# Phase B pipeline: eight-slot layer-input ring, input add three tiles ahead, high split moved to the end of the scalar step, unroll raised to eight

A Trainium2 kernel in raw Bass, reviewed for correctness before it was run.

## The reference

~~~python
import numpy as np
import jax
import jax.numpy as jnp
def _softmax(x, axis=-1):
    return jax.nn.softmax(x, axis=axis)
def _gelu(x):
    return jax.nn.gelu(x, approximate=True)
def _silu(x):
    return jax.nn.silu(x)
def _sigmoid(x):
    return jax.nn.sigmoid(x)
def _layernorm(x, axis=-1, eps=1e-5):
    m = jnp.mean(x, axis=axis, keepdims=True)
    v = jnp.var(x, axis=axis, keepdims=True)
    return (x - m) / jnp.sqrt(v + eps)
def _scatter_add(tgt, idx, src, axis=0):
    return tgt.at[idx].add(src)
def _segment_sum(src, seg, n):
    return jax.ops.segment_sum(src, seg, n)
kernel_name = 'mk_conv_seq_d4_conv_nchw16_8d143f'
def setup_inputs(seed: int = 0):
    np.random.seed(seed)
    _w = jnp.asarray
    def _rec_inputs():
        import jax
        import jax.numpy as jnp
        _gk = jax.random.key(seed)
        x = -7.109e-05 + 0.9999 * jax.random.normal(jax.random.fold_in(_gk, 1), (8, 16, 512, 512), jnp.float32)
        return x
    x = _rec_inputs()
    def _L0_conv_setup():
        import jax, jax.numpy as jnp
        import numpy as np
        def _conv2d_same(x, w, b):
            y = jax.lax.conv_general_dilated(x, w, window_strides=(1, 1), padding=((1, 1), (1, 1)), dimension_numbers=('NCHW', 'OIHW', 'NCHW'))
            return y + b[None, :, None, None]
        key = jax.random.key(seed)
        ks = jax.random.split(key, 5)
        B, C, H, W = (16, 16, 512, 512)
        K = 3
        bound = float(np.sqrt(1.0 / (C * K * K)))
        x = jax.random.normal(ks[0], (B, C, H, W), dtype=jnp.float32)
        w1 = jax.random.uniform(ks[1], (C, C, K, K), minval=-bound, maxval=bound, dtype=jnp.float32)
        b1 = jax.random.uniform(ks[2], (C,), minval=-bound, maxval=bound, dtype=jnp.float32)
        w2 = jax.random.uniform(ks[3], (C, C, K, K), minval=-bound, maxval=bound, dtype=jnp.float32)
        b2 = jax.random.uniform(ks[4], (C,), minval=-bound, maxval=bound, dtype=jnp.float32)
        return {'x': x, 'w1': w1, 'b1': b1, 'w2': w2, 'b2': b2}
    _L0_conv_all = _L0_conv_setup()
    _L0_conv_in = {k: v for k, v in _L0_conv_all.items() if k in ('w1', 'b1', 'w2', 'b2', )}
    del _L0_conv_all
    def _L1_conv_setup():
        import jax, jax.numpy as jnp
        import numpy as np
        def _conv2d_same(x, w, b):
            y = jax.lax.conv_general_dilated(x, w, window_strides=(1, 1), padding=((1, 1), (1, 1)), dimension_numbers=('NCHW', 'OIHW', 'NCHW'))
            return y + b[None, :, None, None]
        key = jax.random.key(seed)
        ks = jax.random.split(key, 5)
        B, C, H, W = (16, 16, 512, 512)
        K = 3
        bound = float(np.sqrt(1.0 / (C * K * K)))
        x = jax.random.normal(ks[0], (B, C, H, W), dtype=jnp.float32)
        w1 = jax.random.uniform(ks[1], (C, C, K, K), minval=-bound, maxval=bound, dtype=jnp.float32)
        b1 = jax.random.uniform(ks[2], (C,), minval=-bound, maxval=bound, dtype=jnp.float32)
        w2 = jax.random.uniform(ks[3], (C, C, K, K), minval=-bound, maxval=bound, dtype=jnp.float32)
        b2 = jax.random.uniform(ks[4], (C,), minval=-bound, maxval=bound, dtype=jnp.float32)
        return {'x': x, 'w1': w1, 'b1': b1, 'w2': w2, 'b2': b2}
    _L1_conv_all = _L1_conv_setup()
    _L1_conv_in = {k: v for k, v in _L1_conv_all.items() if k in ('w1', 'b1', 'w2', 'b2', )}
    del _L1_conv_all
    def _L2_conv_setup():
        import jax, jax.numpy as jnp
        import numpy as np
        WL = 8
        LOSS_TH = 10.0
        BIT = 8
        def _round(x):
            return jnp.round(x)
        def part_quant1(x, mx, bitwidth, en=1):
            if en == 1:
                lsb = 2.0 ** (_round(jnp.log2(mx / 2.0 ** (bitwidth - 1))) + 1.0)
            else:
                lsb = 2.0 ** (_round(jnp.log2(mx / 2.0 ** bitwidth)) + 1.0)
            return _round(x / lsb) * lsb
        key = jax.random.key(seed)
        x = jax.random.normal(key, (1, 16, 1024, 1024), dtype=jnp.float32)
        return {'x': x}
    _L2_conv_all = _L2_conv_setup()
    _L2_conv_in = {k: v for k, v in _L2_conv_all.items() if k in ()}
    del _L2_conv_all
    def _L3_conv_setup():
        import jax, jax.numpy as jnp
        import numpy as np
        def _conv2d_same(x, w, b):
            y = jax.lax.conv_general_dilated(x, w, window_strides=(1, 1), padding=((1, 1), (1, 1)), dimension_numbers=('NCHW', 'OIHW', 'NCHW'))
            return y + b[None, :, None, None]
        key = jax.random.key(seed)
        ks = jax.random.split(key, 5)
        B, C, H, W = (16, 16, 512, 512)
        K = 3
        bound = float(np.sqrt(1.0 / (C * K * K)))
        x = jax.random.normal(ks[0], (B, C, H, W), dtype=jnp.float32)
        w1 = jax.random.uniform(ks[1], (C, C, K, K), minval=-bound, maxval=bound, dtype=jnp.float32)
        b1 = jax.random.uniform(ks[2], (C,), minval=-bound, maxval=bound, dtype=jnp.float32)
        w2 = jax.random.uniform(ks[3], (C, C, K, K), minval=-bound, maxval=bound, dtype=jnp.float32)
        b2 = jax.random.uniform(ks[4], (C,), minval=-bound, maxval=bound, dtype=jnp.float32)
        return {'x': x, 'w1': w1, 'b1': b1, 'w2': w2, 'b2': b2}
    _L3_conv_all = _L3_conv_setup()
    _L3_conv_in = {k: v for k, v in _L3_conv_all.items() if k in ('w1', 'b1', 'w2', 'b2', )}
    del _L3_conv_all
    return {
        "x": x,
        "L0_conv_w1": _L0_conv_in["w1"],
        "L0_conv_b1": _L0_conv_in["b1"],
        "L0_conv_w2": _L0_conv_in["w2"],
        "L0_conv_b2": _L0_conv_in["b2"],
        "L1_conv_w1": _L1_conv_in["w1"],
        "L1_conv_b1": _L1_conv_in["b1"],
        "L1_conv_w2": _L1_conv_in["w2"],
        "L1_conv_b2": _L1_conv_in["b2"],
        "L3_conv_w1": _L3_conv_in["w1"],
        "L3_conv_b1": _L3_conv_in["b1"],
        "L3_conv_w2": _L3_conv_in["w2"],
        "L3_conv_b2": _L3_conv_in["b2"],
    }
def reference(x, L0_conv_w1, L0_conv_b1, L0_conv_w2, L0_conv_b2, L1_conv_w1, L1_conv_b1, L1_conv_w2, L1_conv_b2, L3_conv_w1, L3_conv_b1, L3_conv_w2, L3_conv_b2):
    import jax
    import jax.numpy as jnp
    def _L0_conv_ref(x, w1, b1, w2, b2):
        import jax, jax.numpy as jnp
        import numpy as np
        def _conv2d_same(x, w, b):
            y = jax.lax.conv_general_dilated(x, w, window_strides=(1, 1), padding=((1, 1), (1, 1)), dimension_numbers=('NCHW', 'OIHW', 'NCHW'))
            return y + b[None, :, None, None]
        out = _conv2d_same(x, w1, b1)
        out = jax.nn.relu(out)
        out = _conv2d_same(out, w2, b2)
        return out + x
    def _L1_conv_ref(x, w1, b1, w2, b2):
        import jax, jax.numpy as jnp
        import numpy as np
        def _conv2d_same(x, w, b):
            y = jax.lax.conv_general_dilated(x, w, window_strides=(1, 1), padding=((1, 1), (1, 1)), dimension_numbers=('NCHW', 'OIHW', 'NCHW'))
            return y + b[None, :, None, None]
        out = _conv2d_same(x, w1, b1)
        out = jax.nn.relu(out)
        out = _conv2d_same(out, w2, b2)
        return out + x
    def _L2_conv_ref(x):
        import jax, jax.numpy as jnp
        import numpy as np
        WL = 8
        LOSS_TH = 10.0
        BIT = 8
        def _round(x):
            return jnp.round(x)
        def part_quant1(x, mx, bitwidth, en=1):
            if en == 1:
                lsb = 2.0 ** (_round(jnp.log2(mx / 2.0 ** (bitwidth - 1))) + 1.0)
            else:
                lsb = 2.0 ** (_round(jnp.log2(mx / 2.0 ** bitwidth)) + 1.0)
            return _round(x / lsb) * lsb
        B, N, H, W = x.shape
        wl = WL
        Wb, Hb = (W // wl, H // wl)
        x_left = jnp.pad(x[..., :W - 1], ((0, 0), (0, 0), (0, 0), (1, 0)))
        xc = x - x_left
        In_max = jnp.abs(xc).max()
        x1 = part_quant1(xc, In_max, BIT, en=1)
        b = x1.reshape(B, N, H, Wb, wl).transpose(0, 1, 3, 2, 4)
        c = b.reshape(B, N, Wb, Hb, wl, wl).transpose(0, 2, 3, 1, 4, 5)
        d = c.reshape(B, Wb, Hb, N, wl * wl).transpose(0, 1, 2, 4, 3)[0]
        d1 = jnp.swapaxes(d, -1, -2)
        a1 = d1[:, :, 0:1, :]
        a2 = d1[:, :, 1:2, :]
        a3 = jnp.ones_like(a1)
        a_base = jnp.concatenate([a1, a2, a3], axis=2)
        flat = ((a1.max(-1) - a1.min(-1)).squeeze(-1) < 1e-06) & ((a2.max(-1) - a2.min(-1)).squeeze(-1) < 1e-06)
        ATA = jnp.einsum('whik,whjk->whij', a_base, a_base)
        det = jnp.linalg.det(ATA)
        eye3 = jnp.eye(3, dtype=x.dtype)
        ATA = jnp.where((det == 0)[..., None, None], eye3, ATA)
        ATA_inv = jnp.linalg.inv(ATA)
        base = ATA_inv @ a_base
        p = base @ d
        r = jnp.swapaxes(a_base, -1, -2) @ p
        r1 = part_quant1(jnp.swapaxes(r, -1, -2), In_max, BIT, en=1)
        loss_sum = ((d1 - r1) ** 2).sum(-1)
        rr = jnp.where((loss_sum <= LOSS_TH)[..., None], r1, d1)
        rr = jnp.where(flat[:, :, None, None], d1, rr)
        rr = rr.reshape(Wb, Hb, N, wl, wl).transpose(2, 1, 3, 0, 4).reshape(N, H, W)[None]
        return rr + x_left
    def _L3_conv_ref(x, w1, b1, w2, b2):
        import jax, jax.numpy as jnp
        import numpy as np
        def _conv2d_same(x, w, b):
            y = jax.lax.conv_general_dilated(x, w, window_strides=(1, 1), padding=((1, 1), (1, 1)), dimension_numbers=('NCHW', 'OIHW', 'NCHW'))
            return y + b[None, :, None, None]
        out = _conv2d_same(x, w1, b1)
        out = jax.nn.relu(out)
        out = _conv2d_same(out, w2, b2)
        return out + x
    def _gn(v, G=8, eps=1e-5):
        B_, C_, H_, W_ = v.shape
        g = v.reshape(B_, G, C_ // G, H_, W_)
        m = jnp.mean(g, axis=(2, 3, 4), keepdims=True)
        s = jnp.var(g, axis=(2, 3, 4), keepdims=True)
        return ((g - m) / jnp.sqrt(s + eps)).reshape(v.shape)
    def _ln_c(v, eps=1e-6):
        m = jnp.mean(v, axis=1, keepdims=True)
        s = jnp.var(v, axis=1, keepdims=True)
        return (v - m) / jnp.sqrt(s + eps)
    def _ln_t(v, eps=1e-5):
        m = jnp.mean(v, axis=-1, keepdims=True)
        s = jnp.var(v, axis=-1, keepdims=True)
        return (v - m) / jnp.sqrt(s + eps)
    def _to_tokens(v):
        B_, C_, H_, W_ = v.shape
        return v.reshape(B_, C_, H_ * W_).transpose(0, 2, 1)
    def _from_tokens(t, like):
        B_, C_, H_, W_ = like.shape
        return t.transpose(0, 2, 1).reshape(B_, C_, H_, W_)
    x = _L0_conv_ref(x, L0_conv_w1, L0_conv_b1, L0_conv_w2, L0_conv_b2)
    x = _L1_conv_ref(x, L1_conv_w1, L1_conv_b1, L1_conv_w2, L1_conv_b2)
    x = _L2_conv_ref(x)
    x = _L3_conv_ref(x, L3_conv_w1, L3_conv_b1, L3_conv_w2, L3_conv_b2)
    return x
_drawn_inputs = setup_inputs
def setup_inputs(seed=0):
    import zlib
    import numpy as np
    out = dict(_drawn_inputs(seed))
    spreads = {}
    factors = {'L1_conv_b1': 2.671, 'L3_conv_b1': 6.046}
    for name, (base, spread) in spreads.items():
        noise = np.random.default_rng([zlib.crc32(name.encode()), seed]).standard_normal(out[name].shape)
        drawn = base * np.exp(spread * noise) if base else spread * noise
        out[name] = jnp.asarray(drawn.astype(out[name].dtype))
    for name, factor in factors.items():
        out[name] = (out[name] * factor).astype(out[name].dtype)
    return out
~~~

## The kernel before

This version passed the check below.

Parts that the change does not touch are left out, as marked.

~~~python
import numpy as np
import concourse.bass as bass
from concourse import mybir
from contextlib import ExitStack
F32 = mybir.dt.float32
F32R = mybir.dt.float32r
I32 = mybir.dt.int32
ALU = mybir.AluOpType
ACT = mybir.ActivationFunctionType
AX = mybir.AxisListType
C, H, W = 16, 512, 512
ROWS = 6
TILES = -(-(H + 1) // ROWS)
PAIR = 2 * C
LEAD = 2
BLK = 8
LOSS_TH = 10.0
FLAT_TH = 1e-6
MAGIC = 1.5 * 2.0**23
QUAD_X = (2, 3, 0, 1)
QUAD_Y = (3, 0, 1, 2)
QUAD_H = (0, 1, 2, 3)
CONVS_A = [(QUAD_X, QUAD_H), (QUAD_H, QUAD_Y), (QUAD_Y, QUAD_H), (QUAD_H, QUAD_H)]
CONVS_B = [(QUAD_Y, QUAD_H), (QUAD_H, QUAD_H)]
N_CONV = len(CONVS_A) + len(CONVS_B)
UA = 8
UB = 4
def steps_a(images):
    return images * TILES + UA
def steps_b(images):
    return images * TILES + UB
def build_phase_a(nc, x, bands_d, bias_d, mask_d, x2, consts, gmax):
    images = x.shape[0]
    n_tiles = images * TILES
    n_steps = steps_a(images)
    hi_w, lo_w, bias_t = consts
    XR, YR = 4, 8
    with ExitStack() as ctx:
        def sb(name, shape, dt=F32):
            return ctx.enter_context(nc.sbuf_tensor(name, shape, dt))
        def sem(name):
            return ctx.enter_context(nc.semaphore(name))
        w_raw = sb("w_raw", [128, N_CONV, 3, 128])
        mask = sb("mask", [128, 4, n_steps])
        mbias = sb("mbias", [128, 4, n_steps])
        zeros = sb("zeros", [128, W + 1])
        xw = sb("xw", [128, XR, W])
        yw = sb("yw", [128, YR, W])
        hw = {k: sb(f"hw{k}", [128, 2, W]) for k in (1, 3)}
        tw = {k: sb(f"tw{k}", [128, 2, W]) for k in (1, 3)}
        hi = [sb(f"hi{k}", [128, 2, W + 2], F32R) for k in range(4)]
        lo = [sb(f"lo{k}", [128, 2, W + 2], F32R) for k in range(4)]
        ow = sb("ow", [128, 2, W + 1])
        dw = sb("dw", [128, 2, W])
        tile_max = sb("tile_max", [128, UA])
        acc = sb("acc", [128, UA])
        ps = [ctx.enter_context(nc.psum_tensor(f"ps{k}", [128, 2, W], F32)) for k in range(4)]
        params_in = sem("params_in")
        zeroed = sem("zeroed")
        w_split = sem("w_split")
        x_in = [sem(f"x_in{r}") for r in range(XR)]
        edge_zeroed = sem("edge_zeroed")
        lead_stored = sem("lead_stored")
        conv_done = [sem(f"conv_done{k}") for k in range(4)]
        hi_ready = [sem(f"hi_ready{k}") for k in range(4)]
        lo_ready = [sem(f"lo_ready{k}") for k in range(4)]
        h_filled = {k: sem(f"h_filled{k}") for k in (1, 3)}
        t_ready = {k: sem(f"t_ready{k}") for k in (1, 3)}
        y_main = sem("y_main")
        y_pair = sem("y_pair")
        o_ready = sem("o_ready")
        o_stored = [sem(f"o_stored{r}") for r in range(2)]
        d_ready = sem("d_ready")
        tile_max_ready = sem("tile_max_ready")
        acc_done = sem("acc_done")
        max_ready = sem("max_ready")
        block = ctx.enter_context(nc.Block())
        N_ZERO = 13
        def steps(eng, step):
            for s in range(UA):
                step(s, s, lambda d, r, s=s: (s + d) // r)
            with eng.Fori(0, n_steps // UA - 1) as i:
                for j in range(UA, 2 * UA):
                    step(UA * i + j, j, lambda d, r, j=j: UA // r * i + (j + d) // r)
        @block.sync
        def _(sp):
            sp.dma_start(w_raw[:, :, :, :], bands_d).then_inc(params_in, 16)
            sp.dma_start(bias_t[:, :], bias_d).then_inc(params_in, 16)
            sp.dma_start(mask[:, :, :], mask_d[:, 0:4, 0:n_steps]).then_inc(params_in, 16)
            sp.wait_ge(zeroed, N_ZERO)
            sp.dma_start(x2[0:LEAD * C, :], zeros[0:LEAD * C, :]).then_inc(lead_stored, 16)
            def rows(b, h, k):
                return x[b, :, bass.ds(h, k), :].rearrange("c h w -> h c w")
            def load(n, slot, b, t, edge=None):
                sp.wait_ge(y_main, n + 1)
                top, low = xw[64:128, slot, :], xw[0:64, slot, :]
                if edge == "first":
                    sp.dma_start(top, zeros[64:128, 0:W]).then_inc(x_in[slot], 16)
                else:
                    sp.dma_start(top, rows(b, ROWS * t - 4, 4)).then_inc(x_in[slot], 16)
                if edge == "last":
                    sp.dma_start(xw[32:64, slot, :], zeros[32:64, 0:W]).then_inc(edge_zeroed, 16)
                    sp.wait_ge(edge_zeroed, 16 * (b + 1))
                    sp.dma_start(xw[0:32, slot, :], rows(b, ROWS * t, 2)).then_inc(x_in[slot], 16)
                else:
                    sp.dma_start(low, rows(b, ROWS * t, 4)).then_inc(x_in[slot], 16)
            with sp.Fori(0, images // 2) as u:
                for v in range(2):
# ... lines 109 to 115 left out
                    load(n0 + last, (first + last) % XR, b, last, "last")
            for n in range(n_tiles, n_steps + 1):
                load(n, n % XR, 0, 1)
            sp.wait_ge(lead_stored, 16)
        @block.gpsimd
        def _(pool):
# ... lines 122 to 126 left out
            def step(s, at, _):
                if at >= 7:
                    n = s - 7
                    pool.wait_ge(o_ready, n + 1)
                    if at >= 8:
                        pool.wait_ge(tile_max_ready, n)
# ... lines 133 to 141 left out
        def _(pe):
            pe.wait_ge(w_split, 2)
            def step(s, at, _):
                for k in range(4):
# ... lines 146 to 155 left out
                    for kw in range(3):
# ... lines 157 to 159 left out
                        last = pe.matmul(out, lo_w[:, k, kw, :], h, start=False, stop=kw == 2)
                    last.then_inc(conv_done[k], 1)
            steps(pe, step)
        @block.scalar
        def _(act):
            act.wait_ge(params_in, 48)
            nc.scalar.activation(hi_w[:, :, :, :], w_raw[:, :, :, :], ACT.Copy).then_inc(w_split, 1)
            def split_x(n, r, slot, rounds):
                act.wait_ge(x_in[slot], 32 * (rounds + 1))
                nc.scalar.activation(hi[0][:, r, 1:W + 1], xw[:, slot, :], ACT.Copy) \
                    .then_inc(hi_ready[0], 1)
            def relu_rows(k, n, at, s_pair):
# ... lines 172 to 175 left out
                if at >= 2:
                    act.wait_ge(lo_ready[k], n - 1)
                act.wait_ge(conv_done[k - 1], n + 1)
                nc.scalar.activation(hw[k][:, r, :], ps[k - 1][:, r, :], ACT.Relu, scale=m, bias=b) \
                    .then_inc(h_filled[k], 1)
# ... lines 181 to 183 left out
            def affine_rows(k, n, at):
                r = at % 2
                act.wait_ge(conv_done[k], n + 1)
                if at >= 2:
                    if k == 1:
                        act.wait_ge(y_main, n - 1 + XR)
                    else:
                        act.wait_ge(o_ready, n - 1)
                nc.scalar.activation(tw[k][:, r, :], ps[k][:, r, :], ACT.Identity,
                                     scale=mask[:, k, bass.ds(n, 1)],
                                     bias=mbias[:, k, bass.ds(n, 1)]).then_inc(t_ready[k], 1)
            act.wait_ge(zeroed, N_ZERO)
            split_x(0, 0, 0, 0)
            def step(s, at, quot):
                if at >= 1:
                    act.wait_ge(conv_done[0], s)
                split_x(s + 1, (at + 1) % 2, (at + 1) % XR, quot(1, XR))
                relu_rows(1, s, at, None)
                if at >= 2:
                    affine_rows(1, s - 2, at - 2)
                if at >= 3:
                    n, r = s - 3, (at - 3) % YR
                    act.wait_ge(y_main, n + 2 + XR)
                    nc.scalar.activation(yw[64:96, r, :], yw[96:128, (r + 1) % YR, :], ACT.Copy) \
                        .then_inc(y_pair, 1)
                if at >= 4:
# ... lines 210 to 212 left out
                if at >= 7:
                    n = s - 7
                    act.wait_ge(o_ready, n + 1)
                    act.dma_start(x2[bass.ds((ROWS * n + LEAD) * C, ROWS * C), :],
                                  ow[0:96, (at - 7) % 2, :]).then_inc(o_stored[(at - 7) % 2], 16)
            act.wait_ge(w_split, 4)
            steps(act, step)
            stored = n_steps - 7
            act.wait_ge(o_stored[0], 16 * ((stored + 1) // 2))
            act.wait_ge(o_stored[1], 16 * (stored // 2))
        @block.vector
        def _(dve):
            for k in range(4):
                nc.vector.memset(hi[k][:, :, :].bitcast(F32), 0.0).then_inc(zeroed, 1)
                nc.vector.memset(lo[k][:, :, :].bitcast(F32), 0.0).then_inc(zeroed, 1)
            dve.wait_ge(params_in, 48)
            dve.wait_ge(w_split, 1)
            nc.vector.tensor_tensor(lo_w[:, :, :, :], w_raw[:, :, :, :],
                                    hi_w[:, :, :, :].bitcast(F32), ALU.subtract).then_inc(w_split, 1)
            for k in range(4):
                last = nc.vector.tensor_scalar(mbias[:, k, :], mask[:, k, :], bias_t[:, k:k + 1], None,
                                               ALU.mult)
                if k % 2:
                    last.then_inc(w_split, 1)
            dve.wait_ge(zeroed, N_ZERO)
            nc.vector.sem_inc(y_main, XR)
            def low_part(k, n, r, window):
                dve.wait_ge(hi_ready[k], n + 1)
                nc.vector.tensor_tensor(lo[k][:, r, 1:W + 1], window,
                                        hi[k][:, r, 1:W + 1].bitcast(F32), ALU.subtract) \
                    .then_inc(lo_ready[k], 1)
            def split(k, n, at, window, filled, count):
                r = at % 2
                dve.wait_ge(filled, count)
                if at >= 2:
                    dve.wait_ge(conv_done[k], n - 1)
                nc.vector.tensor_copy(hi[k][:, r, 1:W + 1], window).then_inc(hi_ready[k], 1)
                low_part(k, n, r, window)
            low_part(0, 0, 0, xw[:, 0, :])
            def step(s, at, quot):
                low_part(0, s + 1, (at + 1) % 2, xw[:, (at + 1) % XR, :])
                if at >= 1:
                    n = s - 1
                    split(1, n, at - 1, hw[1][:, (at - 1) % 2, :], h_filled[1], 2 * n + 3)
                if at >= 2:
                    n, r = s - 2, at % 2
                    dve.wait_ge(t_ready[1], n + 1)
                    nc.vector.tensor_tensor(yw[:, (at - 2) % YR, :], tw[1][:, r, :],
                                            xw[:, (at - 2) % XR, :], ALU.add).then_inc(y_main, 1)
                if at >= 3:
                    n = s - 3
                    split(2, n, at - 3, yw[:, (at - 3) % YR, :], y_pair, n + 1)
                if at >= 5:
                    n = s - 5
                    split(3, n, at - 5, hw[3][:, (at - 5) % 2, :], h_filled[3], 2 * n + 3)
                if at >= 6:
                    n, r = s - 6, at % 2
                    dve.wait_ge(t_ready[3], n + 1)
                    if at >= 8:
                        dve.wait_ge(o_stored[r], 16 * quot(-6, 2))
                        dve.wait_ge(d_ready, n - 1)
                    nc.vector.tensor_tensor(ow[0:96, r, 1:W + 1], tw[3][0:96, r, :],
                                            yw[0:96, (at - 6) % YR, :], ALU.add).then_inc(o_ready, 1)
                if at >= 8:
                    n = s - 8
                    dve.wait_ge(d_ready, n + 1)
                    nc.vector.tensor_reduce(tile_max[0:96, at % UA:at % UA + 1], dw[0:96, at % 2, :],
                                            AX.X, ALU.max, apply_absolute_value=True) \
                        .then_inc(tile_max_ready, 1)
                    dve.wait_ge(tile_max_ready, n + 1)
                    a = acc[0:96, at % UA:at % UA + 1]
                    nc.vector.tensor_tensor(a, a, tile_max[0:96, at % UA:at % UA + 1],
                                            ALU.max).then_inc(acc_done, 1)
            steps(dve, step)
            dve.wait_ge(acc_done, n_steps - 8)
            nc.vector.tensor_reduce(gmax[:, 0:1], acc[:, :], AX.X, ALU.max).then_inc(max_ready, 1)
            dve.wait_ge(max_ready, 2)
def build_phase_q(nc, x2, rr, gmax):
    HB = H // BLK
    HALF = W // 2
    WC = 32
    NB = WC // BLK
    CB = C * NB
    NCH = HALF // WC
    RC = BLK * C
    NPX = float(BLK * BLK)
    with ExitStack() as ctx:
        def sb(name, shape, dt=F32):
            return ctx.enter_context(nc.sbuf_tensor(name, shape, dt))
        def sem(name):
            return ctx.enter_context(nc.semaphore(name))
# ... lines 304 to 306 left out
        prod = [sb(f"prod{a}", [128, RC, WC]) for a in range(2)]
        fit = sb("fit_q", [128, 2, RC, WC])
        miss = sb("miss", [128, RC, WC])
        mom = sb("mom", [128, 3, C, NB])
# ... lines 311 to 323 left out
        sums = [ctx.enter_context(nc.psum_tensor(f"sum{k}", [128, BLK, CB], F32)) for k in range(4)]
# ... lines 325 to 343 left out
        N_READY = 10
# ... lines 345 to 365 left out
        def _(sp):
# ... lines 367 to 384 left out
            def store(n, r):
                sp.wait_ge(kept, n + 1)
                for half in range(2):
                    sp.dma_start(dst[:, :, bass.ds(WC * n + HALF * half, WC)],
                                 fit[HB * half:HB * (half + 1), r, :, :]).then_inc(r_stored[r], 16)
            chunks(sp, step)
            store(NCH - 1, 1)
# ... lines 392 to 395 left out
        def _(act):
# ... lines 397 to 414 left out
            def step(n, r, edge):
# ... lines 416 to 421 left out
                act.wait_ge(fit_ready, n + 1)
                affine(fit[:, r, :, :], inv, magic).then_inc(fit_scaled, 1)
                act.wait_ge(fit_scaled, n + 1)
                affine(fit[:, r, :, :], lsb, magic_lsb).then_inc(fit_rounded, 1)
            chunks(act, step)
            square(NCH - 1)
        @block.tensor
        def _(pe):
# ... lines 430 to 450 left out
            sum_loss(NCH - 1)
        @block.vector
        def _(dve):
            v = nc.vector
            v.tensor_scalar(q[:, 0:1], gmax[:, 1:2], float(2.0**0.5), None, ALU.mult).then_inc(ready, 1)
            v.memset(magic, MAGIC).then_inc(ready, 1)
# ... lines 457 to 488 left out
            def products(n, r, later):
# ... lines 490 to 492 left out
                D = rows(d[:, r, :, :].bitcast(F32))
# ... lines 494 to 497 left out
            def misses(n, r):
                dve.wait_ge(fit_rounded, n + 1)
                v.tensor_tensor(miss[:, :, :], d[:, r, :, :].bitcast(F32), fit[:, r, :, :],
                                ALU.subtract).then_inc(miss_ready, 1)
            def flatness(r):
# ... lines 503 to 517 left out
            def coefficients(n, r):
                dve.wait_ge(summed, 3 * n + 3)
                for a in range(3):
                    v.tensor_reduce(mom[:, a, :, :].rearrange("p c b -> p (c b)"),
                                    sums[a][:, :, :].rearrange("p r n -> p n r"), AX.X, ALU.add) \
                        .then_inc(chain, 1)
                count[0] += 3
# ... lines 525 to 528 left out
                ts(sm(1), sm(1), NPX, ALU.mult)
                for x_, y_, z_, op in ((s12, s2, s1, ALU.add), (s1, s12, s2, ALU.add),
                                       (s1, s22, s1, ALU.subtract), (s11, s2, s2, ALU.subtract)):
                    tt(sm(2), x_, y_, ALU.mult)
# ... lines 533 to 538 left out
                for k, (x_, y_, s_) in enumerate(((s1, s1, s11), (s1, s2, s12), (s2, s2, s22))):
                    tt(sm(3 + k), x_, y_, ALU.mult)
                    then(v.scalar_tensor_tensor(sm(3 + k), sm(3 + k), -1.0 / NPX, s_, ALU.mult, ALU.add))
                c11, c12, c22 = sm(3), sm(4), sm(5)
                tt(sm(6), c11, c22, ALU.mult)
                tt(sm(7), c12, c12, ALU.mult)
                tt(sm(6), sm(6), sm(7), ALU.subtract)
                ts(sm(7), sm(6), 0.0, ALU.is_equal)
                tt(sm(6), sm(6), sm(7), ALU.add)
                then(v.reciprocal(sm(6), sm(6)))
                g3 = mom[:, 2, :, :]
                for a, s_ in enumerate((s1, s2)):
                    tt(tmp[:, :, :], g3, over_c(s_), ALU.mult)
                    then(v.scalar_tensor_tensor(cen[:, a, :, :], tmp[:, :, :], -1.0 / NPX,
                                                mom[:, a, :, :], ALU.mult, ALU.add))
                for a, own in enumerate((c22, c11)):
                    tt(coef[:, a, :, :], cen[:, a, :, :], over_c(own), ALU.mult)
                    tt(tmp[:, :, :], cen[:, 1 - a, :, :], over_c(c12), ALU.mult)
                    tt(coef[:, a, :, :], coef[:, a, :, :], tmp[:, :, :], ALU.subtract)
                    tt(coef[:, a, :, :], coef[:, a, :, :], over_c(sm(6)), ALU.mult)
                tt(tmp[:, :, :], coef[:, 0, :, :], over_c(s1), ALU.mult)
                tt(coef[:, 2, :, :], g3, tmp[:, :, :], ALU.subtract)
                tt(tmp[:, :, :], coef[:, 1, :, :], over_c(s2), ALU.mult)
                tt(coef[:, 2, :, :], coef[:, 2, :, :], tmp[:, :, :], ALU.subtract)
                ts(coef[:, 2, :, :], coef[:, 2, :, :], 1.0 / NPX, ALU.mult)
                tt(keep[:, :, :], mom[:, 2, :, :], mom[:, 2, :, :], ALU.is_equal)
                tt(keep[:, :, :], keep[:, :, :], over_c(sm(1)), ALU.mult)
                for a in range(3):
                    then(v.copy_predicated(coef[:, a, :, :], keep[:, :, :].bitcast(I32), mom[:, a, :, :]))
            def select(n, r):
                dve.wait_ge(loss_summed, n + 1)
                then(v.tensor_reduce(loss[:, :, :].rearrange("p c b -> p (c b)"),
                                     sums[3][:, :, :].rearrange("p r n -> p n r"), AX.X, ALU.add))
                ts(loss[:, :, :], loss[:, :, :], LOSS_TH, ALU.is_le)
                ts(loss[:, :, :], loss[:, :, :], -1.0, ALU.mult, 1.0, ALU.add)
                tt(loss[:, :, :], loss[:, :, :], over_c(flat[:, r:r + 1, :]), ALU.max)
                v.copy_predicated(cells(fit[:, r, :, :]), by_block(loss[:, :, :].bitcast(I32)),
                                  cells(d[:, r, :, :].bitcast(F32))).then_inc(kept, 1)
                dve.wait_ge(kept, n + 1)
            def fits(n, r, later):
                if later:
                    dve.wait_ge(r_stored[r], 16 * (n + r))
                D = rows(d[:, r, :, :].bitcast(F32))
                for out, a in ((fit[:, r, :, :], 0), (prod[0][:, :, :], 1)):
                    for k in range(BLK):
                        shape = [128, C, NB, BLK]
                        base = D[:, k, a:a + 1, :].rearrange("p c (b k) -> p c b k", k=BLK)
                        o = rows(out)[:, k, :, :].rearrange("p c (b k) -> p c b k", k=BLK)
                        p = coef[:, a, :, :].rearrange("p c (b k) -> p c b k", k=1)
                        v.tensor_tensor(o, base.broadcast_to(shape), p.broadcast_to(shape), ALU.mult) \
                            .then_inc(chain, 1)
                count[0] += 2 * BLK
                dve.wait_ge(chain, count[0])
                f = fit[:, r, :, :]
                tt(f, f, prod[0][:, :, :], ALU.add)
                v.tensor_tensor(cells(f), cells(f), by_block(coef[:, 2, :, :]), ALU.add) \
                    .then_inc(fit_ready, 1)
            def step(n, r, edge):
                count[0] = 0
                products(n, r, edge != "first")
                if edge != "first":
                    misses(n - 1, 1 - r)
                flatness(r)
                coefficients(n, r)
                if edge != "first":
                    select(n - 1, 1 - r)
                fits(n, r, edge != "first")
                dve.sem_clear(chain)
            v.sem_inc(r_stored[1], 32)
            chunks(dve, step)
            count[0] = 0
            misses(NCH - 1, 1)
            select(NCH - 1, 1)
def build_phase_b(nc, x2, rr, mask_d, out, consts):
    images = out.shape[0]
    n_tiles = images * TILES
    n_steps = steps_b(images)
    hi_w, lo_w, bias_t = consts
    XR = 4
    K0 = len(CONVS_A)
    with ExitStack() as ctx:
        def sb(name, shape, dt=F32):
            return ctx.enter_context(nc.sbuf_tensor(name, shape, dt))
        def sem(name):
            return ctx.enter_context(nc.semaphore(name))
        mask = sb("mask_b", [128, n_steps])
        mbias = sb("mbias_b", [128, n_steps])
        left = sb("left", [128, XR, W])
        fit = sb("fit", [128, XR, W])
        xw = sb("xw_b", [128, XR, W])
        hw = sb("hw_b", [128, 2, W])
        hi = [sb(f"hi_b{k}", [128, 2, W + 2], F32R) for k in range(2)]
        lo = [sb(f"lo_b{k}", [128, 2, W + 2], F32R) for k in range(2)]
        ow = sb("ow_b", [128, 2, W])
        ps = [ctx.enter_context(nc.psum_tensor(f"ps_b{k}", [128, 2, W], F32)) for k in range(2)]
        params_in = sem("params_in_b")
        ready = sem("ready_b")
        tile_in = [sem(f"tile_in{r}") for r in range(XR)]
        x_ready = sem("x_ready_b")
        conv_done = [sem(f"conv_done_b{k}") for k in range(2)]
        hi_ready = [sem(f"hi_ready_b{k}") for k in range(2)]
        lo_ready = [sem(f"lo_ready_b{k}") for k in range(2)]
        h_filled = sem("h_filled_b")
        o_ready = sem("o_ready_b")
        o_stored = [sem(f"o_stored_b{r}") for r in range(2)]
        block = ctx.enter_context(nc.Block())
        N_READY = 6
        def steps(eng, step):
            for s in range(UB):
                step(s, s, lambda d, r, s=s: (s + d) // r)
            with eng.Fori(0, n_steps // UB - 1) as i:
                for j in range(UB, 2 * UB):
                    step(UB * i + j, j, lambda d, r, j=j: UB // r * i + (j + d) // r)
        @block.sync
        def _(sp):
            sp.dma_start(mask[:, :], mask_d[:, 4, 0:n_steps]).then_inc(params_in, 16)
            def load(n, slot, g, t):
                sp.wait_ge(x_ready, n + 1)
                for buf, src, row, w in ((left, x2, g, W), (fit, rr, t, W)):
                    sp.dma_start(buf[96:128, slot, :], src[bass.ds(ROWS * C * row, PAIR), 0:w]) \
                        .then_inc(tile_in[slot], 16)
                    sp.dma_start(buf[0:96, slot, :], src[bass.ds(ROWS * C * row + PAIR, ROWS * C), 0:w]) \
                        .then_inc(tile_in[slot], 16)
            with sp.Fori(0, images // 2) as u:
                for v in range(2):
                    first = TILES * v
                    n0 = 2 * TILES * u + first
                    with sp.Fori(0, TILES // XR) as i:
                        for j in range(XR):
                            load(n0 + (XR * i + j), (first + j) % XR, n0 + (XR * i + j), XR * i + j)
                    for t in range(TILES // XR * XR, TILES):
                        load(n0 + t, (first + t) % XR, n0 + t, t)
            for n in range(n_tiles, n_steps + 2):
                load(n, n % XR, 0, 0)
        @block.gpsimd
        def _(pool):
            pool.memset(hw[:, :, :], 0.0).then_inc(ready, 1)
            def store(n, r, rounds, b, t, rows):
                pool.wait_ge(o_ready, n + 1)
                pool.dma_start(out[b, :, bass.ds(ROWS * t, rows), :].rearrange("c h w -> h c w"),
                               ow[0:rows * C, r, :]).then_inc(o_stored[r], 16)
            with pool.Fori(0, images) as b:
                with pool.Fori(0, TILES // 2 - 1) as i:
                    for r in range(2):
                        store(TILES * b + (2 * i + r), r, None, b, 2 * i + r, ROWS)
                for r in range(2):
                    t = TILES - 2 + r
                    store(TILES * b + t, r, None, b, t, min(ROWS, H - ROWS * t))
            for r in range(2):
                pool.wait_ge(o_stored[r], 16 * (n_tiles // 2))
        @block.tensor
        def _(pe):
            pe.wait_ge(ready, N_READY)
            def step(s, at, _):
                for k in range(2):
                    if at < 2 * k:
                        continue
                    n, r = s - 2 * k, at % 2
                    pe.wait_ge(lo_ready[k], n + 1)
                    if at - 2 * k >= 2:
                        if k == 0:
                            pe.wait_ge(h_filled, 2 * n - 3)
                        else:
                            pe.wait_ge(o_ready, n - 1)
                    o = ps[k][:, r, :]
                    for kw in range(3):
                        h, l = hi[k][:, r, kw:kw + W], lo[k][:, r, kw:kw + W]
                        pe.matmul(o, hi_w[:, K0 + k, kw, :], h, start=kw == 0, stop=False)
                        pe.matmul(o, hi_w[:, K0 + k, kw, :], l, start=False, stop=False)
                        last = pe.matmul(o, lo_w[:, K0 + k, kw, :], h, start=False, stop=kw == 2)
                    last.then_inc(conv_done[k], 1)
            steps(pe, step)
        @block.scalar
        def _(act):
            act.wait_ge(ready, N_READY)
            def split_x(n, r, slot):
                act.wait_ge(x_ready, n + 1 + XR)
                nc.scalar.activation(hi[0][:, r, 1:W + 1], xw[:, slot, :], ACT.Copy) \
                    .then_inc(hi_ready[0], 1)
            split_x(0, 0, 0)
            def step(s, at, quot):
                if at >= 1:
                    act.wait_ge(conv_done[0], s)
                split_x(s + 1, (at + 1) % 2, (at + 1) % XR)
                r = at % 2
                m, b = mask[:, bass.ds(s, 1)], mbias[:, bass.ds(s, 1)]
                if at >= 1:
                    act.wait_ge(h_filled, 2 * s - 1)
                if at >= 2:
                    act.wait_ge(lo_ready[1], s - 1)
                act.wait_ge(conv_done[0], s + 1)
                nc.scalar.activation(hw[:, r, :], ps[0][:, r, :], ACT.Relu, scale=m, bias=b) \
                    .then_inc(h_filled, 1)
                if at >= 1:
                    nc.scalar.activation(hw[96:128, 1 - r, :], ps[0][0:32, r, :], ACT.Relu,
                                         scale=m[0:32, :], bias=b[0:32, :]).then_inc(h_filled, 1)
            steps(act, step)
        @block.vector
        def _(dve):
            for k in range(2):
                nc.vector.memset(hi[k][:, :, :].bitcast(F32), 0.0).then_inc(ready, 1)
                nc.vector.memset(lo[k][:, :, :].bitcast(F32), 0.0).then_inc(ready, 1)
            dve.wait_ge(params_in, 16)
            nc.vector.tensor_scalar(mbias[:, :], mask[:, :], bias_t[:, K0:K0 + 1], None, ALU.mult) \
                .then_inc(ready, 1)
            dve.wait_ge(ready, N_READY)
            nc.vector.sem_inc(x_ready, XR)
            def layer_input(n, slot, rounds):
                dve.wait_ge(tile_in[slot], 64 * (rounds + 1))
                nc.vector.tensor_tensor(xw[:, slot, :], fit[:, slot, :], left[:, slot, :], ALU.add) \
                    .then_inc(x_ready, 1)
            def low_part(k, n, r, window):
                dve.wait_ge(hi_ready[k], n + 1)
                nc.vector.tensor_tensor(lo[k][:, r, 1:W + 1], window,
                                        hi[k][:, r, 1:W + 1].bitcast(F32), ALU.subtract) \
                    .then_inc(lo_ready[k], 1)
            layer_input(0, 0, 0)
            layer_input(1, 1, 0)
            low_part(0, 0, 0, xw[:, 0, :])
            def step(s, at, quot):
                low_part(0, s + 1, (at + 1) % 2, xw[:, (at + 1) % XR, :])
                if at >= 1:
                    n, r = s - 1, (at - 1) % 2
                    dve.wait_ge(h_filled, 2 * n + 3)
                    if at >= 3:
                        dve.wait_ge(conv_done[1], n - 1)
                    nc.vector.tensor_copy(hi[1][:, r, 1:W + 1], hw[:, r, :]).then_inc(hi_ready[1], 1)
                    low_part(1, n, r, hw[:, r, :])
                if at >= 2:
                    n, r = s - 2, at % 2
                    dve.wait_ge(conv_done[1], n + 1)
                    if at >= 4:
                        dve.wait_ge(o_stored[r], 16 * quot(-2, 2))
                    nc.vector.scalar_tensor_tensor(ow[0:96, r, :], ps[1][0:96, r, :],
                                                   bias_t[0:96, K0 + 1:K0 + 2],
                                                   xw[0:96, (at - 2) % XR, :], ALU.add, ALU.add) \
                        .then_inc(o_ready, 1)
                    dve.wait_ge(o_ready, s - 1)
                layer_input(s + 2, (at + 2) % XR, quot(2, XR))
            steps(dve, step)
def build(nc, x, bands_d, bias_d, mask_d, out):
    images = x.shape[0]
    x2 = nc.dram_tensor("layer1_rows", [(LEAD + ROWS * (steps_a(images) - 7)) * C, W + 1], F32).ap()
    rr = nc.dram_tensor("layer2_rows", [(LEAD + ROWS * TILES) * C, W], F32).ap()
    with ExitStack() as ctx:
        hi_w = ctx.enter_context(nc.sbuf_tensor("hi_w", [128, N_CONV, 3, 128], F32R))
        lo_w = ctx.enter_context(nc.sbuf_tensor("lo_w", [128, N_CONV, 3, 128], F32R))
        bias_t = ctx.enter_context(nc.sbuf_tensor("bias_t", [128, N_CONV], F32))
        gmax = ctx.enter_context(nc.sbuf_tensor("gmax", [128, 2], F32))
        consts = (hi_w, lo_w, bias_t)
        build_phase_a(nc, x, bands_d, bias_d, mask_d, x2, consts, gmax)
        build_phase_q(nc, x2, rr, gmax)
        build_phase_b(nc, x2, rr, mask_d, out, consts)
def lay_out_bands(ws):
    bands = np.zeros((128, N_CONV, 3, 128), ws[0].dtype)
    for k, (w, (src, dst)) in enumerate(zip(ws, CONVS_A + CONVS_B)):
        for out_row in range(ROWS):
            for kh in range(3):
                row = out_row + kh
                p = PAIR * src[row // 2] + C * (row % 2)
                m = PAIR * dst[out_row // 2] + C * (out_row % 2)
                bands[p:p + C, k, :, m:m + C] = w[:, :, kh, :].transpose(1, 2, 0)
    return bands
def lay_out_bias(bs):
    t = np.zeros((128, N_CONV), bs[0].dtype)
    for k, (b, (_, dst)) in enumerate(zip(bs, CONVS_A + CONVS_B)):
        for out_row in range(ROWS):
            m = PAIR * dst[out_row // 2] + C * (out_row % 2)
            t[m:m + C, k] = b
    return t
def row_masks(images):
    t = np.zeros((128, 5, steps_a(images)), np.float32)
    starts = [-3, -2, -1, 0, -1]
    for k, (_, dst) in enumerate(CONVS_A + CONVS_B[:1]):
        for out_row in range(ROWS):
            m = PAIR * dst[out_row // 2] + C * (out_row % 2)
            n = np.arange(images * TILES)
            h = ROWS * (n % TILES) + starts[k] + out_row
            t[m:m + C, k, :len(n)] = ((h >= 0) & (h < H)).astype(np.float32)
    return t
def kernel(x, L0_conv_w1, L0_conv_b1, L0_conv_w2, L0_conv_b2, L1_conv_w1, L1_conv_b1, L1_conv_w2,
           L1_conv_b2, L3_conv_w1, L3_conv_b1, L3_conv_w2, L3_conv_b2):
    import concourse.bacc as bacc
    from concourse.bass_utils import run_bass_kernel_spmd
    x = np.ascontiguousarray(x)
    ws = [np.asarray(w) for w in (L0_conv_w1, L0_conv_w2, L1_conv_w1, L1_conv_w2, L3_conv_w1, L3_conv_w2)]
    bs = [np.asarray(b) for b in (L0_conv_b1, L0_conv_b2, L1_conv_b1, L1_conv_b2, L3_conv_b1, L3_conv_b2)]
    arrays = {"x_in": x, "bands_in": lay_out_bands(ws), "bias_in": lay_out_bias(bs),
              "mask_in": row_masks(x.shape[0])}
    nc = bacc.Bacc("TRN2", target_bir_lowering=False, num_devices=1)
    args = [nc.dram_tensor(name, a.shape, mybir.dt.from_np(a.dtype), kind="ExternalInput").ap()
            for name, a in arrays.items()]
    out = nc.dram_tensor("out", x.shape, F32, kind="ExternalOutput").ap()
    build(nc, *args, out)
    r = run_bass_kernel_spmd(nc, [arrays], core_ids=[0])
    return r.results[0]["out"]
~~~

## The change

The last residual block (phase B) should keep its engines further apart, so that the vector engine's input add no longer waits for the output add issued just before it. The summed input `xw` gets its own ring of `YR = 8` slots while `left` and `fit` stay at four. `layer_input` runs three tiles ahead, and the scalar engine writes the high half two tiles ahead, at the end of its step. `UB` becomes 8 so that the slot index `at % YR` stays static in the unrolled loop.

~~~diff
--- before.py
+++ after.py
@@ -23,9 +23,9 @@
 CONVS_A = [(QUAD_X, QUAD_H), (QUAD_H, QUAD_Y), (QUAD_Y, QUAD_H), (QUAD_H, QUAD_H)]
 CONVS_B = [(QUAD_Y, QUAD_H), (QUAD_H, QUAD_H)]
 N_CONV = len(CONVS_A) + len(CONVS_B)
 UA = 8
-UB = 4
+UB = 8
 def steps_a(images):
     return images * TILES + UA
 def steps_b(images):
     return images * TILES + UB
@@ -613,9 +613,9 @@
     images = out.shape[0]
     n_tiles = images * TILES
     n_steps = steps_b(images)
     hi_w, lo_w, bias_t = consts
-    XR = 4
+    XR, YR = 4, 8
     K0 = len(CONVS_A)
     with ExitStack() as ctx:
         def sb(name, shape, dt=F32):
             return ctx.enter_context(nc.sbuf_tensor(name, shape, dt))
@@ -624,9 +624,9 @@
         mask = sb("mask_b", [128, n_steps])
         mbias = sb("mbias_b", [128, n_steps])
         left = sb("left", [128, XR, W])
         fit = sb("fit", [128, XR, W])
-        xw = sb("xw_b", [128, XR, W])
+        xw = sb("xw_b", [128, YR, W])
         hw = sb("hw_b", [128, 2, W])
         hi = [sb(f"hi_b{k}", [128, 2, W + 2], F32R) for k in range(2)]
         lo = [sb(f"lo_b{k}", [128, 2, W + 2], F32R) for k in range(2)]
         ow = sb("ow_b", [128, 2, W])
@@ -667,9 +667,9 @@
                         for j in range(XR):
                             load(n0 + (XR * i + j), (first + j) % XR, n0 + (XR * i + j), XR * i + j)
                     for t in range(TILES // XR * XR, TILES):
                         load(n0 + t, (first + t) % XR, n0 + t, t)
-            for n in range(n_tiles, n_steps + 2):
+            for n in range(n_tiles, n_steps + 3):
                 load(n, n % XR, 0, 0)
         @block.gpsimd
         def _(pool):
             pool.memset(hw[:, :, :], 0.0).then_inc(ready, 1)
@@ -710,17 +710,15 @@
             steps(pe, step)
         @block.scalar
         def _(act):
             act.wait_ge(ready, N_READY)
-            def split_x(n, r, slot):
+            def high_part(n, r, slot):
                 act.wait_ge(x_ready, n + 1 + XR)
                 nc.scalar.activation(hi[0][:, r, 1:W + 1], xw[:, slot, :], ACT.Copy) \
                     .then_inc(hi_ready[0], 1)
-            split_x(0, 0, 0)
+            high_part(0, 0, 0)
+            high_part(1, 1, 1)
             def step(s, at, quot):
-                if at >= 1:
-                    act.wait_ge(conv_done[0], s)
-                split_x(s + 1, (at + 1) % 2, (at + 1) % XR)
                 r = at % 2
                 m, b = mask[:, bass.ds(s, 1)], mbias[:, bass.ds(s, 1)]
                 if at >= 1:
                     act.wait_ge(h_filled, 2 * s - 1)
@@ -731,8 +729,9 @@
                     .then_inc(h_filled, 1)
                 if at >= 1:
                     nc.scalar.activation(hw[96:128, 1 - r, :], ps[0][0:32, r, :], ACT.Relu,
                                          scale=m[0:32, :], bias=b[0:32, :]).then_inc(h_filled, 1)
+                high_part(s + 2, r, (at + 2) % YR)
             steps(act, step)
         @block.vector
         def _(dve):
             for k in range(2):
@@ -742,22 +741,24 @@
             nc.vector.tensor_scalar(mbias[:, :], mask[:, :], bias_t[:, K0:K0 + 1], None, ALU.mult) \
                 .then_inc(ready, 1)
             dve.wait_ge(ready, N_READY)
             nc.vector.sem_inc(x_ready, XR)
-            def layer_input(n, slot, rounds):
+            def layer_input(n, at, rounds):
+                slot = at % XR
                 dve.wait_ge(tile_in[slot], 64 * (rounds + 1))
-                nc.vector.tensor_tensor(xw[:, slot, :], fit[:, slot, :], left[:, slot, :], ALU.add) \
+                nc.vector.tensor_tensor(xw[:, at % YR, :], fit[:, slot, :], left[:, slot, :], ALU.add) \
                     .then_inc(x_ready, 1)
             def low_part(k, n, r, window):
                 dve.wait_ge(hi_ready[k], n + 1)
                 nc.vector.tensor_tensor(lo[k][:, r, 1:W + 1], window,
                                         hi[k][:, r, 1:W + 1].bitcast(F32), ALU.subtract) \
                     .then_inc(lo_ready[k], 1)
             layer_input(0, 0, 0)
             layer_input(1, 1, 0)
+            layer_input(2, 2, 0)
             low_part(0, 0, 0, xw[:, 0, :])
             def step(s, at, quot):
-                low_part(0, s + 1, (at + 1) % 2, xw[:, (at + 1) % XR, :])
+                low_part(0, s + 1, (at + 1) % 2, xw[:, (at + 1) % YR, :])
                 if at >= 1:
                     n, r = s - 1, (at - 1) % 2
                     dve.wait_ge(h_filled, 2 * n + 3)
                     if at >= 3:
@@ -770,12 +771,13 @@
                     if at >= 4:
                         dve.wait_ge(o_stored[r], 16 * quot(-2, 2))
                     nc.vector.scalar_tensor_tensor(ow[0:96, r, :], ps[1][0:96, r, :],
                                                    bias_t[0:96, K0 + 1:K0 + 2],
-                                                   xw[0:96, (at - 2) % XR, :], ALU.add, ALU.add) \
+                                                   xw[0:96, (at - 2) % YR, :], ALU.add, ALU.add) \
                         .then_inc(o_ready, 1)
-                    dve.wait_ge(o_ready, s - 1)
-                layer_input(s + 2, (at + 2) % XR, quot(2, XR))
+                if at >= 5:
+                    dve.wait_ge(o_ready, s - 4)
+                layer_input(s + 3, at + 3, quot(3, XR))
             steps(dve, step)
 def build(nc, x, bands_d, bias_d, mask_d, out):
     images = x.shape[0]
     x2 = nc.dram_tensor("layer1_rows", [(LEAD + ROWS * (steps_a(images) - 7)) * C, W + 1], F32).ap()
~~~

## The check

The check is the build for the chip, then a run in the instruction-level simulator with its race detector on. The run must end, and the outputs must be finite and agree with the reference within bounds. The ways it can end:

A. it passes
B. a data race: two accesses to the same memory (SBUF, PSUM or DRAM) that nothing orders, a PSUM bank conflict among them
C. a semaphore race: a wait that different increments can meet, or an increment or clear that is not ordered with a wait and can change what the wait sees
D. deadlock or hang: instructions wait on each other for ever, whether the build finds the cycle, the simulator stops, or the run times out
E. NaN or inf turns up in an output or on the way
F. wrong values: finite, but they differ from the reference by more than the check allows
G. a read of memory that was never written or still holds another tile's data, or an access out of bounds
H. the build refuses the kernel: no space, an operand or instruction that the hardware rules do not allow, or a check of the builder such as low-precision accumulation
I. the chip stops the program with an error

## The review, before the run

**Sizes.** `TILES` is 86. With 8 images `n_tiles` is 688, and `steps_b` goes from 692 to 696. Eight unrolled steps plus `n_steps // UB - 1` = 86 trips of eight give s = 0..695. `mask_d` has `steps_a` = 696 columns, so `mask_d[:, 4, 0:n_steps]` still fits. The extra `xw` slots cost 8 KiB per partition, which is small.

**`left` and `fit` (four slots).** Loads run for n = 0..698, and `layer_input` runs for 0, 1, 2 and s + 3, which is also 0..698. `sp.wait_ge(x_ready, n + 1)` with the initial `sem_inc(x_ready, XR)` means that `layer_input(n-4)` has finished. `quot(3, XR)` is 2i + (j+3)//4, the right round, and each round adds 64. Safe.

**`xw` (eight slots).** `layer_input(s + 3)` overwrites tile s-5.
- The output add of tile s-5 is covered by `dve.wait_ge(o_ready, s - 4)`.
- The scalar read by `high_part(s-5)` is covered by the vector engine's earlier `hi_ready[0]` wait.
- The low-part read is covered through `lo_ready[0]`, PE and `conv_done[1]`.
- At s = 5 the first reuse is tile 8 over tile 0, and the guard `at >= 5` starts there. Safe.

**`hi[0]` and `lo[0]` (two slots).** `high_part(s + 2, r, ...)` follows `act.wait_ge(conv_done[0], s + 1)`. Conv 0 of tile s has therefore read the slot, and PE had already waited for `lo_ready[0] >= s + 1`. `low_part(0, s + 1)` waits for `hi_ready[0] >= s + 2`. That increment comes after `conv_done[0] >= s`, so `lo[0]` of tile s-1 is free. Safe without the removed wait.

**`hw`, `hi[1]`, `lo[1]`, PSUM.** These waits are unchanged. Each `ps[k][:, r, :]` is 512 fp32, one 2 KiB bank, as the Trainium skill's page "PSUM — Partial Sum Buffer" gives it. PE and its readers alternate banks under `h_filled` and `o_ready`.

**Steady-state cycles.** `high_part(s+2)` needs `layer_input(s+2)` from vector step s-1. Vector step s needs scalar step s up to its relu, and PE step s needs vector step s-1. There is no cycle. The last `high_part(697)` needs `x_ready` 702, and the total is 703.

**`ow` and `o_stored`.** This place deserves the least trust, because the step count changed and the store count did not. The vector engine runs, for every step with `at >= 4`, `dve.wait_ge(o_stored[r], 16 * quot(-2, 2))`. This asks for (s-2)//2 finished stores in slot r. The gpsimd engine stores only real tiles: per image 42 trips of two plus two, 86 in all. That is 688 stores, 344 per slot, so each `o_stored[r]` ends at 5504.

- Before the change, the last steps are s = 690 and 691. They ask for 688//2 = 344 and 689//2 = 344, which is 5504 and exactly met. Four drain steps were the most that this wait could bear.
- After the change, s = 692 (i = 85, j = 12) asks slot 0 for 4·85 + 10//2 = 345 stores, or 5520. The loop continues to s = 695, which asks for 346.

No instruction supplies the 345th store. Gpsimd finishes its loop after tile 687 and then only waits for 5504, which it gets. The vector engine stops at s = 692 before `layer_input(695)`. The scalar engine then waits for ever for `x_ready` or `h_filled` progress, and PE for `lo_ready`. All 688 output tiles have been stored by then, but the block never ends. Nothing caps the wait at `n_tiles` or skips the output add for drain tiles.

**Numerics.** The arithmetic and the operands are the same, and drain tiles have zero masks.

Chances: A 2%, B 2%, C 1%, D 93%, E 0%, F 1%, G 0%, H 1%, I 0%.

Forecast: D

## The result

The version deadlocked.

~~~text
DeadlockException: Deadlock detected!
simulate(): machine quiescent with 7 timeline(s) still parked — deadlock:
  core 0 I-4450: parked on SemWait { wait: SyncWait { sync_type: semaphore, id: 158, ant_name: Some("x_ready_b"), wait_mode: sem_ge_reg, wait_value: None, wait_reg: Some("Activation_tmp_4447") }, receive_overhead_ns: 8 }
  core 0 I-4727: parked on SemWait { wait: SyncWait { sync_type: semaphore, id: 167, ant_name: Some("o_stored_b0"), wait_mode: sem_ge_reg, wait_value: None, wait_reg: Some("DVE_tmp_4724") }, receive_overhead_ns: 7 }
  core 0 I-4729: parked on DeviceAcquire { device: Engine { engine: DVE, component: WAIT_STAGE }, role: OTHER, parts: DeviceParts { mask: 65535, mode: 0 } }
  core 0 I-4810: parked on SemWait { wait: SyncWait { sync_type: semaphore, id: 97, ant_name: Some("barrier_Pool_Activation_PE_DVE_SP_release"), wait_mode: sem_ge_imm, wait_value: Some(1), wait_reg: None }, receive_overhead_ns: 0 }
  core 0 I-4812: parked on SemWait { wait: SyncWait { sync_type: semaphore, id: 96, ant_name: Some("barrier_Pool_Activation_PE_DVE_SP_gather"), wait_mode: sem_ge_imm, wait_value: Some(4), wait_reg: None }, receive_overhead_ns: 8 }
  core 0 I-5015: parked on SemWait { wait: SyncWait { sync_type: semaphore, id: 163, ant_name: Some("lo_ready_b0"), wait_mode: sem_ge_reg, wait_value: None, wait_reg: Some("PE_tmp_4197") }, receive_overhead_ns: 12 }
  core 0 I-5029: parked on DeviceAcquire { device: Engine { engine: Activation, component: WAIT_STAGE }, role: OTHER, parts: DeviceParts { mask: 65535, mode: 0 } }
  The program has branches, so an instruction said to be still to come may never run.
  Core 0: DVE is stuck at I-4727 (TensorScalarPtr, kernel.py:773): o_stored_b0 (Sem167) is 5504 and must be >= 5520. Everything found on this core that adds to it has run; PL I-3848 (DMACopy, kernel.py:678) is the last in program order.
  Core 0: ACT is stuck at I-4450 (Activation, kernel.py:716): x_ready_b (Sem158) is 699 and must be >= 700. DVE I-4638 (TensorTensor, kernel.py:748) adds 1 on each pass of its loop, and DVE is stuck in that loop at I-4727; 7 more instructions would add to it.
  Core 0: SP is stuck at I-4810 (EventSemaphore, just after kernel.py:660): barrier_Pool_Activation_PE_DVE_SP_release (Sem97) is 0 and must be >= 1. PL I-4813 (EventSemaphore) would add 4, but comes 1 instruction after I-4812, where PL is stuck.
[cut]
~~~

## The repair

A later version passed the same check. Against the failing version:

~~~diff
--- before.py
+++ after.py
@@ -22,19 +22,27 @@
 QUAD_H = (0, 1, 2, 3)
 CONVS_A = [(QUAD_X, QUAD_H), (QUAD_H, QUAD_Y), (QUAD_Y, QUAD_H), (QUAD_H, QUAD_H)]
 CONVS_B = [(QUAD_Y, QUAD_H), (QUAD_H, QUAD_H)]
 N_CONV = len(CONVS_A) + len(CONVS_B)
 UA = 8
 UB = 8
 def steps_a(images):
     return images * TILES + UA
 def steps_b(images):
-    return images * TILES + UB
+    return images * TILES + 2
+def run_steps(eng, step, n_steps, unroll):
+    for s in range(unroll):
+        step(s, s, lambda d, r, s=s: (s + d) // r)
+    with eng.Fori(0, n_steps // unroll - 1) as i:
+        for j in range(unroll, 2 * unroll):
+            step(unroll * i + j, j, lambda d, r, j=j: unroll // r * i + (j + d) // r)
+    for s in range(n_steps // unroll * unroll, n_steps):
+        step(s, s, lambda d, r, s=s: (s + d) // r)
 def build_phase_a(nc, x, bands_d, bias_d, mask_d, x2, consts, gmax):
     images = x.shape[0]
     n_tiles = images * TILES
     n_steps = steps_a(images)
     hi_w, lo_w, bias_t = consts
     XR, YR = 4, 8
     with ExitStack() as ctx:
         def sb(name, shape, dt=F32):
             return ctx.enter_context(nc.sbuf_tensor(name, shape, dt))
@@ -71,23 +79,19 @@
         o_ready = sem("o_ready")
         o_stored = [sem(f"o_stored{r}") for r in range(2)]
         d_ready = sem("d_ready")
         tile_max_ready = sem("tile_max_ready")
         acc_done = sem("acc_done")
         max_ready = sem("max_ready")
         block = ctx.enter_context(nc.Block())
         N_ZERO = 13
         def steps(eng, step):
-            for s in range(UA):
-                step(s, s, lambda d, r, s=s: (s + d) // r)
-            with eng.Fori(0, n_steps // UA - 1) as i:
-                for j in range(UA, 2 * UA):
-                    step(UA * i + j, j, lambda d, r, j=j: UA // r * i + (j + d) // r)
+            run_steps(eng, step, n_steps, UA)
         @block.sync
         def _(sp):
             sp.dma_start(w_raw[:, :, :, :], bands_d).then_inc(params_in, 16)
             sp.dma_start(bias_t[:, :], bias_d).then_inc(params_in, 16)
             sp.dma_start(mask[:, :, :], mask_d[:, 0:4, 0:n_steps]).then_inc(params_in, 16)
             sp.wait_ge(zeroed, N_ZERO)
             sp.dma_start(x2[0:LEAD * C, :], zeros[0:LEAD * C, :]).then_inc(lead_stored, 16)
             def rows(b, h, k):
                 return x[b, :, bass.ds(h, k), :].rearrange("c h w -> h c w")
@@ -638,23 +642,19 @@
         conv_done = [sem(f"conv_done_b{k}") for k in range(2)]
         hi_ready = [sem(f"hi_ready_b{k}") for k in range(2)]
         lo_ready = [sem(f"lo_ready_b{k}") for k in range(2)]
         h_filled = sem("h_filled_b")
         o_ready = sem("o_ready_b")
         o_stored = [sem(f"o_stored_b{r}") for r in range(2)]
         block = ctx.enter_context(nc.Block())
         N_READY = 6
         def steps(eng, step):
-            for s in range(UB):
-                step(s, s, lambda d, r, s=s: (s + d) // r)
-            with eng.Fori(0, n_steps // UB - 1) as i:
-                for j in range(UB, 2 * UB):
-                    step(UB * i + j, j, lambda d, r, j=j: UB // r * i + (j + d) // r)
+            run_steps(eng, step, n_steps, UB)
         @block.sync
         def _(sp):
             sp.dma_start(mask[:, :], mask_d[:, 4, 0:n_steps]).then_inc(params_in, 16)
             def load(n, slot, g, t):
                 sp.wait_ge(x_ready, n + 1)
                 for buf, src, row, w in ((left, x2, g, W), (fit, rr, t, W)):
                     sp.dma_start(buf[96:128, slot, :], src[bass.ds(ROWS * C * row, PAIR), 0:w]) \
                         .then_inc(tile_in[slot], 16)
                     sp.dma_start(buf[0:96, slot, :], src[bass.ds(ROWS * C * row + PAIR, ROWS * C), 0:w]) \
~~~

## Which parts matter

Each of these was run through the same check:

- only the part of the repair at lines 31 to 31 (from `return images * TILES + UB`) of the failing version: deadlocked, as before
- the repair without its part at lines 80 to 84 (from `for s in range(UA):`) of the failing version: passed the check
- the repair without its part at lines 647 to 651 (from `for s in range(UB):`) of the failing version: deadlocked, as before

## Why

**The fault.** `UB = 8` sets the unroll, but through `return images * TILES + UB` it also sets the number of drain steps. With 8 images and `TILES` = 86 there are 688 tiles. The step count grew from 692 to 696, while the number of output stores stayed at 688.

**Demand.** In each vector step with `at >= 4`, the output add is preceded by `dve.wait_ge(o_stored[r], 16 * quot(-2, 2))`. That asks for (s-2)//2 finished stores in slot r.

- At s = 690 and 691 the wait asks for 344 stores, or 5504.
- At s = 692 (i = 85, j = 12) it asks slot 0 for 4·85 + 10//2 = 345, or 5520.

**Supply.** The gpsimd loop stores 86 tiles per image. That is 344 stores per slot, and 344·16 = 5504. The tool prints both numbers: `o_stored_b0 (Sem167) is 5504 and must be >= 5520`, and says that everything that adds to it has run.

**How the rest parks.** In a vector step the output add stands before `layer_input(s + 3, ...)`. The vector engine halts at s = 692, so `layer_input(695)` is never issued. `x_ready` stands at 4 + 695 = 699.

- The scalar engine waits on the vector engine. `high_part(695)`, at the end of scalar step 693, needs 695 + 1 + 4 = 700; the tool prints 699 against 700.
- PE waits on the vector engine. PE step 694 needs `lo_ready[0]` >= 695. Its increment comes from `low_part(0, 694)` in vector step 693, behind the halt. The tool parks PE on `lo_ready_b0` and does not print the value in the text shown.
- SP has finished: its last load, n = 698, needs 699. SP and gpsimd are parked at the block's closing barrier.

This is not a cycle. One wait asks for an increment that no instruction provides, and the others stand behind it.

**The repair.** `return images * TILES + 2` gives 690 steps, just enough: tile 687 is output at s = 689. The largest demand is then 687//2 = 343 stores, below the 344 supplied. This removes the impossible wait.

The count 690 is not a multiple of eight. The old `steps` would run 8 + 8·85 = 688 steps and drop s = 688 and 689. Tiles 686 and 687 would get no output add, and gpsimd's `pool.wait_ge(o_ready, n + 1)` would ask for 687 when only 686 arrive. The run with line 31 alone deadlocked, and so did the repair without its change at lines 647 to 651. Their messages are not shown, so the account of these two hangs is from the code. `run_steps` adds the missing tail in phase B, so both parts are needed.

The change in phase A has nothing to do with the fault. Its 696 steps are a multiple of eight, so its tail is empty, and the repair without that part passed.

The repair keeps the eight-slot `xw` ring, the input add three tiles ahead and the moved `high_part`. Since it passed, those were not the cause. It is a cure: the wait stays in place and can now be met.

Another edit, such as keeping the step count and skipping the output add and its wait once s - 2 >= `n_tiles`, would also touch the `o_ready` waits behind it. Not run.

## On a chip

It would hang there too: the wait for 5520 on `o_stored[0]` has no instruction left to meet it, whatever the timing. This rests on the counts in the code. The Trainium skill's page "Debugging Trainium Hangs" names unsatisfiable semaphore waits as a cause of kernel hangs, which end in the execute's timeout.

## The review in hindsight

The review was right in both letter and cause. The deciding step was to set the wait's demand beside a producer whose count had not changed: "the step count changed and the store count did not". It then worked out s = 692 with real numbers, and the 5504 and 5520 it named are those the tool printed. Checking the old version also paid off: "Four drain steps were the most that this wait could bear" shows why `UB = 4` passed.

One small looseness remains. It wrote that "The scalar engine then waits for ever for x_ready or h_filled progress". Only the scalar engine increments `h_filled`, and its own earlier steps supply the 2s - 1 that it waits for, so that semaphore could not be what it lacked. Counting on to `high_part(695)` would have given `x_ready` 700 against 699, as the tool reports. The forecast did not depend on this.

## What to carry to other kernels

When an unroll factor changes, look for other quantities computed from it, above all the number of drain steps. For the last steps, compare each semaphore wait's demand with the total that its producer will ever supply, especially where the producer's loop counts real tiles and the waiter's loop counts steps. If the step count is then cut to something that is not a multiple of the unroll, check that the loop still runs the remainder: here the cut alone deadlocked too.
